# A change to a kernel

A Trainium2 kernel in raw Bass. Each change is traced through the code before it is run; then its result is given, and at the end why.

## The inputs

From the reference program:

~~~python
kernel_name = 'mk_xattn_seq_d1_seqx_r4_2725b1'
~~~

The reference program's inputs, by name, type and shape:

~~~text
x: float32 [32, 256, 256]
ctx_1024: float32 [32, 256, 256]
L0_xattn_W_qkv: float32 [768, 256]
L0_xattn_b_qkv: float32 [768]
L0_xattn_W_o: float32 [256, 256]
L0_xattn_b_o: float32 [256]
L0_xattn_ln_gamma: float32 [256]
L0_xattn_ln_beta: float32 [256]
~~~

## The kernel

This version passes the check below.

~~~python
from contextlib import ExitStack
import concourse.bass as bass
from concourse import mybir
F32 = mybir.dt.float32
F32R = mybir.dt.float32r
ALU = mybir.AluOpType
ACT = mybir.ActivationFunctionType
AX = mybir.AxisListType
P = 128
B = 32
S = 256
D = 256
H = 16
DK = D // H
KT = D // P
GROUPS = 4
GH = H // GROUPS
PAIRS = H // 2
MP = PAIRS // KT
HALF = 64
PARTS = 3 * DK
ROWS = PARTS + 2
EPS = 1e-5
SCALE = 1.0 / DK ** 0.5
BANKS = 3
SHARED = [
    (0, 0, "qk0", 1), (0, 1, "max_turn1", -1), (0, 2, "stack", 0, 6), (0, 3, "stack", 0, 7),
    (1, 0, "qk1", 1), (1, 1, "stack", 1, 0), (1, 2, "out_turn", -2, 0), (1, 2, "out_turn", -2, 1), (1, 3, "stack", 1, 1),
    (2, 0, "v", 0), (2, 1, "max_turn0", 0), (2, 1, "ctx_turn", -2), (2, 2, "stack", 1, 2), (2, 3, "stack", 1, 3),
    (3, 0, "out_proj", -2), (3, 1, "stack", 1, 4), (3, 3, "stack", 1, 5), (3, 3, "nothing", 0),
]
FIRST_SLOT, LAST_SLOT = -1, B + 2
LOOP_FROM, LOOP_TO = 4, B - 4
def live(batch):
    return not isinstance(batch, int) or 0 <= batch < B
def uses_at(g, i):
    return [(k, use) for k, use in enumerate(SHARED) if use[0] == g and use[1] == i]
def last_use(n, k):
    slot, k = n, k - BANKS
    while True:
        if k < 0:
            slot, k = slot - 1, k + len(SHARED)
        if isinstance(slot, int) and slot < FIRST_SLOT:
            return None
        if SHARED[k][2] != "nothing" and live(slot + SHARED[k][3]):
            return slot, SHARED[k]
        k -= BANKS
def wait(eng, sem, value):
    if not isinstance(value, int) or value > 0:
        eng.wait_ge(sem, value)
def slots(eng, slot):
    for n in range(FIRST_SLOT, LOOP_FROM):
        slot(n, n % 2)
    with eng.Fori(LOOP_FROM, LOOP_TO, 2) as n:
        slot(n, 0)
        slot(n + 1, 1)
    for n in range(LOOP_TO, LAST_SLOT + 1):
        slot(n, n % 2)
def xattn_kernel(nc, x_t, c_t, x, w, b_q_k, b_v, rows, select, ident_in, ones_rows_in, out):
    with ExitStack() as ctx:
        def sb(name, shape, dt=F32):
            return ctx.enter_context(nc.sbuf_tensor(name, shape, dt))
        def sem(name):
            return ctx.enter_context(nc.semaphore(name))
        w_raw = sb("w_raw", [P, KT, 4, D])
        w_hi = sb("w_hi", [P, KT, 4, D], F32R)
        w_lo = sb("w_lo", [P, KT, 4, D], F32R)
        sel_raw = sb("sel_raw", [P, 4, MP, P])
        sel = sb("sel", [P, 4, MP, P], F32R)
        bias_qk = sb("bias_qk", [P, 2 * KT])
        bias_v = sb("bias_v", [P, KT])
        bias_v_wide = sb("bias_v_wide", [P, KT, P])
        row_params = sb("row_params", [P, 3, D])
        bias_out = sb("bias_out", [P, D])
        ident = sb("ident", [P, P])
        ones_rows = sb("ones_rows", [P, 1])
        xc_raw = [sb(f"xc_raw{p}", [P, 2, KT, S]) for p in range(2)]
        xc_hi = [sb(f"xc_hi{p}", [P, 2, KT, S], F32R) for p in range(2)]
        xc_lo = [sb(f"xc_lo{p}", [P, 2, KT, S], F32R) for p in range(2)]
        qk_raw = [sb(f"qk_raw{m}", [P, 2, S]) for m in range(KT)]
        qk_hi = [sb(f"qk_hi{m}", [P, 2, S], F32R) for m in range(KT)]
        qk_lo = [sb(f"qk_lo{m}", [P, 2, S], F32R) for m in range(KT)]
        stack = [sb(f"stack{p}", [P, PAIRS, 2, S], F32R) for p in range(2)]
        v_ones = [sb(f"v_ones{p}", [P, KT, H, 2 * DK]) for p in range(2)]
        row_max = sb("row_max", [P, KT, 2, PAIRS])
        neg_max = [sb(f"neg_max{m}", [P, KT, 2, 2, MP]) for m in range(2)]
        neg_max_t = [sb(f"neg_max_t{m}", [4 * MP, S], F32R) for m in range(2)]
        probs = sb("probs", [P, 2 * GH, KT, S])
        ctx_t = [sb(f"ctx_t{p}", [P, GROUPS, S]) for p in range(2)]
        inv_sum = sb("inv_sum", [P, KT, H])
        context = sb("context", [P, KT, D])
        context_hi = sb("context_hi", [P, KT, S], F32R)
        context_lo = sb("context_lo", [P, KT, S], F32R)
        x_in = [sb(f"x_in{p}", [P, KT, D]) for p in range(2)]
        z = [sb(f"z{p}", [P, KT, D]) for p in range(2)]
        stats = sb("stats", [P, KT, 6])
        mean_var = [sb(f"mean_var{p}", [P, KT, 2]) for p in range(2)]
        log_var = sb("log_var", [P, KT])
        rstd = sb("rstd", [P, KT])
        eps_col = sb("eps_col", [P, 1])
        one_col = sb("one_col", [P, 1])
        normed = [sb(f"normed{p}", [P, KT, D]) for p in range(2)]
        max_dram = [nc.dram_tensor(f"max_dram{m}", [2, 2, MP * S], F32).ap() for m in range(2)]
        shared = [ctx.enter_context(nc.psum_tensor(f"shared{k}", [P, 512], F32)) for k in range(BANKS)]
        max_ps = [ctx.enter_context(nc.psum_tensor(f"max_ps{k}", [P, KT, S], F32)) for k in range(2)]
        score_ps = [ctx.enter_context(nc.psum_tensor(f"score_ps{k}", [P, KT, S], F32)) for k in range(2)]
        ctx_ps = ctx.enter_context(nc.psum_tensor("ctx_ps", [P, 512], F32))
        weights_in, consts_in, rows_in = sem("weights_in"), sem("consts_in"), sem("rows_in")
        weights_split, consts_done, ones_set = sem("weights_split"), sem("consts_done"), sem("ones_set")
        bias_prod, bias_out_done = sem("bias_prod"), sem("bias_out_done")
        xc_in = [sem(f"xc_in{p}") for p in range(2)]
        x_in_loaded = [sem(f"x_in_loaded{p}") for p in range(2)]
        xc_hi_done, xc_lo_done = sem("xc_hi_done"), sem("xc_lo_done")
        qk_full, qk_raw_done = sem("qk_full"), sem("qk_raw_done")
        stack_full, stack_done = sem("stack_full"), sem("stack_done")
        v_full, v_done = sem("v_full"), sem("v_done")
        max_t_full = [sem(f"max_t_full{m}") for m in range(2)]
        max_t_done = [sem(f"max_t_done{m}") for m in range(2)]
        out_turn_full, context_done = sem("out_turn_full"), sem("context_done")
        ctx_turn_full, context_lo_done = sem("ctx_turn_full"), sem("context_lo_done")
        out_full, z_done = sem("out_full"), sem("z_done")
        qk_hi_done, qk_lo_done = sem("qk_hi_done"), sem("qk_lo_done")
        max_full, max_done = sem("max_full"), sem("max_done")
        neg_hi_done, neg_lo_done = sem("neg_hi_done"), sem("neg_lo_done")
        max_out = [sem(f"max_out{m}") for m in range(2)]
        max_rows_in = [sem(f"max_rows_in{m}") for m in range(2)]
        score_full, exp_done = sem("score_full"), sem("exp_done")
        ctx_full, ctx_taken = sem("ctx_full"), sem("ctx_taken")
        inv_done, context_hi_done = sem("inv_done"), sem("context_hi_done")
        x_bias_done = sem("x_bias_done")
        stats_done, mean_var_done = sem("stats_done"), sem("mean_var_done")
        log_done, rstd_done = sem("log_done"), sem("rstd_done")
        norm_done, gamma_done, beta_done = sem("norm_done"), sem("gamma_done"), sem("beta_done")
        stored = [sem(f"stored{p}") for p in range(2)]
        block = ctx.enter_context(nc.Block())
        @block.sync
        def _(sp):
            def load_xc(b, par):
                wait(sp, xc_lo_done, 2 * (b - 1))
                sp.dma_start(xc_raw[par][:, 0], x_t[b].rearrange("(k p) s -> p k s", p=P)).then_inc(xc_in[par], 16)
                sp.dma_start(xc_raw[par][:, 1], c_t[b].rearrange("(k p) s -> p k s", p=P)).then_inc(xc_in[par], 16)
            def max_rows(b, par, half):
                wait(sp, max_t_done[half], b + 1)
                sp.dma_start(max_dram[half].rearrange("e a (j s) -> (e a j) s", s=S),
                             neg_max_t[half][:, :].bitcast(F32)).then_inc(max_out[half], 16)
                sp.wait_ge(max_out[half], 16 * (b + 1))
                for side in range(2):
                    row = HALF * side + PARTS
                    sp.dma_start(stack[par][row:row + 2, MP * half:MP * (half + 1), 0, :].bitcast(F32),
                                 max_dram[half][side].rearrange("a (j s) -> a j s", s=S)
                                 ).then_inc(max_rows_in[half], 16)
            def slot(n, par):
                if live(n - 1):
                    max_rows(n - 1, 1 - par, 1)
                if live(n + 3):
                    load_xc(n + 3, 1 - par)
                if live(n - 1):
                    wait(sp, z_done, n - 2)
                    sp.dma_start(x_in[1 - par][:, :, :], x[n - 1].rearrange("(t p) d -> p t d", p=P)
                                 ).then_inc(x_in_loaded[1 - par], 16)
                if live(n - 3):
                    wait(sp, beta_done, n - 2)
                    sp.dma_start(out[n - 3].rearrange("(t p) d -> p t d", p=P), normed[1 - par][:, :, :]
                                 ).then_inc(stored[1 - par], 16)
                if live(n):
                    max_rows(n, par, 0)
            sp.dma_start(w_raw[:, :, :, :], w.rearrange("(k p) a d -> p k a d", p=P)).then_inc(weights_in, 16)
            load_xc(0, 0)
            sp.dma_start(sel_raw[:, :, :, :], select).then_inc(consts_in, 16)
            sp.dma_start(bias_qk[:, :], b_q_k).then_inc(consts_in, 16)
            sp.dma_start(ones_rows[:, :], ones_rows_in).then_inc(consts_in, 16)
            load_xc(1, 1)
            sp.dma_start(bias_v[:, :], b_v).then_inc(rows_in, 16)
            sp.dma_start(row_params[:, :, :], rows.unsqueeze(0).broadcast_to([P, 3, D])).then_inc(rows_in, 16)
            sp.dma_start(ident[:, :], ident_in).then_inc(rows_in, 16)
            slots(sp, slot)
            for p in range(2):
                sp.wait_ge(stored[p], 16 * B // 2)
        @block.tensor
        def _(pe):
            def three_passes(dst, stationary, moving):
                terms = [(a, c, k) for k in range(KT) for a, c in ((0, 0), (1, 0), (0, 1))]
                for t, (a, c, k) in enumerate(terms):
                    mm = nc.tensor.matmul(dst, stationary[a](k), moving[c](k), start=t == 0, stop=t == len(terms) - 1)
                return mm
            def bank_read(n, k):
                last = last_use(n, k)
                if last is None:
                    return
                b, what = last[0] + last[1][3], last[1][2]
                if what in ("qk0", "qk1"):
                    pe.wait_ge(qk_raw_done, 2 * b + int(what[2]) + 1)
                elif what == "stack":
                    pe.wait_ge(stack_done, PAIRS * b + last[1][4] + 1)
                elif what == "v":
                    pe.wait_ge(v_done, b + 1)
                elif what in ("max_turn0", "max_turn1"):
                    pe.wait_ge(max_t_done[int(what[8])], b + 1)
                elif what == "out_turn":
                    pe.wait_ge(context_done, KT * b + last[1][4] + 1)
                elif what == "ctx_turn":
                    pe.wait_ge(context_lo_done, b + 1)
                else:
                    pe.wait_ge(z_done, b + 1)
            def shared_work(k, use, n, par):
                b, what = n + use[3], use[2]
                if what == "nothing" or not live(b):
                    return
                bp = (par + use[3]) % 2
                ps = shared[k % BANKS]
                if what in ("qk0", "qk1"):
                    m = int(what[2])
                    pe.wait_ge(xc_lo_done, 2 * (b + 1))
                    bank_read(n, k)
                    for a in range(2):
                        mm = three_passes(ps[:, a * S:(a + 1) * S],
                                          [lambda kt, a=a, t=t: t[:, kt, a, m * P:(m + 1) * P] for t in (w_hi, w_lo)],
                                          [lambda kt, a=a, t=t: t[bp][:, a, kt, :] for t in (xc_hi, xc_lo)])
                    mm.then_inc(qk_full, 1)
                elif what == "stack":
                    pair = use[4]
                    m, j = divmod(pair, MP)
                    pe.wait_ge(qk_lo_done, 2 * b + m + 1)
                    bank_read(n, k)
                    for a in range(2):
                        nc.tensor.matmul(ps[:, a * S:(a + 1) * S], sel[:, 2 * a, j, :], qk_hi[m][:, a, :],
                                         start=True, stop=False)
                        mm = nc.tensor.matmul(ps[:, a * S:(a + 1) * S], sel[:, 2 * a + 1, j, :], qk_lo[m][:, a, :],
                                              start=False, stop=True)
                    mm.then_inc(stack_full, 1)
                elif what == "v":
                    bank_read(n, k)
                    for t in range(KT):
                        mm = three_passes(ps[:, t * D:(t + 1) * D],
                                          [lambda kt, t=t, u=u: u[bp][:, 1, kt, t * P:(t + 1) * P] for u in (xc_hi, xc_lo)],
                                          [lambda kt, u=u: u[:, kt, 2, :] for u in (w_hi, w_lo)])
                    mm.then_inc(v_full, 1)
                elif what in ("max_turn0", "max_turn1"):
                    half = int(what[8])
                    pe.wait_ge(neg_lo_done, 2 * b + half + 1)
                    bank_read(n, k)
                    for t in range(KT):
                        mm = nc.tensor.transpose(ps[0:4 * MP, t * P:(t + 1) * P],
                                                 neg_max[half][:, t].rearrange("p e a j -> p (e a j)"), ident[:, :])
                    mm.then_inc(max_t_full[half], 1)
                elif what == "out_turn":
                    t = use[4]
                    pe.wait_ge(ctx_taken, GROUPS * (b + 1))
                    bank_read(n, k)
                    for g in range(GROUPS):
                        mm = nc.tensor.transpose(ps[:, g * P:(g + 1) * P], ctx_t[bp][:, g, t * P:(t + 1) * P], ident[:, :])
                    mm.then_inc(out_turn_full, 1)
                elif what == "ctx_turn":
                    pe.wait_ge(context_done, KT * (b + 1))
                    bank_read(n, k)
                    for k2 in range(KT):
                        for t in range(KT):
                            mm = nc.tensor.transpose(ps[:, k2 * S + t * P:k2 * S + (t + 1) * P],
                                                     context[:, t, k2 * P:(k2 + 1) * P], ident[:, :])
                    mm.then_inc(ctx_turn_full, 1)
                else:
                    pe.wait_ge(context_lo_done, b + 1)
                    bank_read(n, k)
                    for t in range(KT):
                        mm = three_passes(ps[:, t * D:(t + 1) * D],
                                          [lambda kt, t=t, u=u: u[:, kt, t * P:(t + 1) * P] for u in (context_hi, context_lo)],
                                          [lambda kt, u=u: u[:, kt, 3, :] for u in (w_hi, w_lo)])
                    mm.then_inc(out_full, 1)
            def slot(n, par):
                for g in range(GROUPS):
                    for i in range(GH):
                        c, pair, base = GH * g + i, 2 * g + i // 2, HALF * (i % 2)
                        if live(n):
                            if i % 2 == 0:
                                pe.wait_ge(stack_done, PAIRS * n + pair + 1)
                            wait(pe, max_done, H * n + c - 1)
                            for t in range(KT):
                                mm = nc.tensor.matmul(max_ps[c % 2][:, t, :],
                                                      stack[par][base:base + PARTS, pair, 0, t * P:(t + 1) * P],
                                                      stack[par][base:base + PARTS, pair, 1, :], start=True, stop=True)
                            mm.then_inc(max_full, 1)
                        if live(n - 1):
                            if g % 2 == 0 and i == 0:
                                pe.wait_ge(max_rows_in[g // 2], 32 * n)
                            wait(pe, exp_done, H * (n - 1) + c - 1)
                            for t in range(KT):
                                mm = nc.tensor.matmul(score_ps[c % 2][:, t, :],
                                                      stack[1 - par][base:base + ROWS, pair, 1, t * P:(t + 1) * P],
                                                      stack[1 - par][base:base + ROWS, pair, 0, :], start=True, stop=True)
                            mm.then_inc(score_full, 1)
                        if i == 1:
                            b, vg, bp = (n - 2, GROUPS - 1, par) if g == 0 else (n - 1, g - 1, 1 - par)
                            if live(b):
                                group = GROUPS * b + vg
                                pe.wait_ge(exp_done, GH * (group + 1))
                                pe.wait_ge(v_done, b + 1)
                                wait(pe, ctx_taken, group)
                                for t in range(KT):
                                    for j in range(GH):
                                        mm = nc.tensor.matmul(ctx_ps[32 * j:32 * j + 32, 0:S],
                                                              v_ones[bp][:, t, GH * vg + j, :],
                                                              probs[:, GH * (vg % 2) + j, t, :],
                                                              start=t == 0, stop=t == KT - 1)
                                mm.then_inc(ctx_full, 1)
                        for k, use in uses_at(g, i):
                            shared_work(k, use, n, par)
            pe.wait_ge(weights_split, 2)
            pe.wait_ge(consts_done, 2)
            for kt in range(KT):
                mm = nc.tensor.matmul(ctx_ps[:, 0:D], bias_v_wide[:, kt, :], w_raw[:, kt, 3, :],
                                      start=kt == 0, stop=kt == KT - 1)
            mm.then_inc(bias_prod, 1)
            slots(pe, slot)
        @block.scalar
        def _(act):
            def shared_read(k, use, n, par):
                b, what = n + use[3], use[2]
                if not live(b) or what in ("out_turn", "out_proj", "nothing"):
                    return
                bp = (par + use[3]) % 2
                ps = shared[k % BANKS]
                if what in ("qk0", "qk1"):
                    m = int(what[2])
                    act.wait_ge(qk_full, 2 * b + m + 1)
                    wait(act, qk_lo_done, 2 * b + m - 1)
                    nc.scalar.activation(qk_raw[m][:, 0, :], ps[:, 0:S], ACT.Identity, bias=bias_qk[:, 2 * m:2 * m + 1])
                    nc.scalar.activation(qk_raw[m][:, 1, :], ps[:, S:2 * S], ACT.Identity,
                                         bias=bias_qk[:, 2 * m + 1:2 * m + 2]).then_inc(qk_raw_done, 1)
                elif what == "stack":
                    act.wait_ge(stack_full, PAIRS * b + use[4] + 1)
                    nc.scalar.activation(stack[bp][:, use[4], :, :].rearrange("p a s -> p (a s)"), ps[:, :], ACT.Identity,
                                         bias=ones_rows[:, 0:1]).then_inc(stack_done, 1)
                elif what == "v":
                    act.wait_ge(v_full, b + 1)
                    nc.scalar.copy(v_ones[bp][:, :, :, 0:DK].rearrange("p t h d -> p (t h) d"),
                                   ps[:, :].rearrange("p (h d) -> p h d", d=DK)).then_inc(v_done, 1)
                elif what in ("max_turn0", "max_turn1"):
                    half = int(what[8])
                    act.wait_ge(max_t_full[half], b + 1)
                    wait(act, max_out[half], 16 * b)
                    nc.scalar.copy(neg_max_t[half][:, :], ps[0:4 * MP, 0:S]).then_inc(max_t_done[half], 1)
                else:
                    act.wait_ge(ctx_turn_full, b + 1)
                    nc.scalar.copy(context_hi[:, :, :].rearrange("p k s -> p (k s)"), ps[:, :]).then_inc(context_hi_done, 1)
            def slot(n, par):
                for g in range(GROUPS):
                    for i in range(GH):
                        c = GH * g + i
                        if live(n - 1):
                            act.wait_ge(score_full, H * (n - 1) + c + 1)
                            nc.scalar.activation(probs[:, GH * (g % 2) + i, :, :], score_ps[c % 2][:, :, :], ACT.Exp,
                                                 scale=SCALE).then_inc(exp_done, 1)
                        for k, use in uses_at(g, i):
                            shared_read(k, use, n, par)
                        if i == 2:
                            b, vg, bp = (n - 2, GROUPS - 1, par) if g == 0 else (n - 1, g - 1, 1 - par)
                            if live(b):
                                act.wait_ge(ctx_full, GROUPS * b + vg + 1)
                                nc.scalar.copy(ctx_t[bp][:, vg, :], ctx_ps[:, 0:S]).then_inc(ctx_taken, 1)
                        if (g, i) == (0, 1) and live(n - 3):
                            act.wait_ge(mean_var_done, KT * (n - 2))
                            wait(act, norm_done, KT * (n - 3))
                            nc.scalar.activation(log_var[:, :], mean_var[1 - par][:, :, 1], ACT.Ln,
                                                 bias=eps_col[:, 0:1]).then_inc(log_done, 1)
                            act.wait_ge(log_done, n - 2)
                            nc.scalar.activation(rstd[:, :], log_var[:, :], ACT.Exp, scale=-0.5).then_inc(rstd_done, 1)
            nc.scalar.preload_act_table_set("natural_log_exp_and_others")
            act.wait_ge(consts_in, 48)
            act.wait_ge(ones_set, 3)
            slots(act, slot)
        @block.vector
        def _(dve):
            def negate(n, half):
                hi, lo = neg_max[half][:, :, :, 0, :], neg_max[half][:, :, :, 1, :]
                top = row_max[:, :, :, MP * half:MP * (half + 1)]
                dve.wait_ge(max_done, H * n + H // 2 * (half + 1))
                nc.vector.tensor_scalar(hi.bitcast(F32R), top, -1.0, None, ALU.mult).then_inc(neg_hi_done, 1)
                dve.wait_ge(neg_hi_done, 2 * n + half + 1)
                nc.vector.scalar_tensor_tensor(out=lo, in0=top, scalar=-1.0, in1=hi, op0=ALU.mult,
                                               op1=ALU.subtract).then_inc(neg_lo_done, 1)
            def divide(b, bank_of):
                for t in range(KT):
                    dve.wait_ge(out_turn_full, KT * b + t + 1)
                    heads = shared[bank_of[t]][:, :].rearrange("p (h c) -> p h c", c=2 * DK)
                    nc.vector.reciprocal(inv_sum[:, t, :], heads[:, :, DK]).then_inc(inv_done, 1)
                for t in range(KT):
                    heads = shared[bank_of[t]][:, :].rearrange("p (h c) -> p h c", c=2 * DK)
                    dve.wait_ge(inv_done, KT * b + t + 1)
                    nc.vector.tensor_tensor(context[:, t, :].rearrange("p (h d) -> p h d", d=DK), heads[:, :, 0:DK],
                                            inv_sum[:, t, :].unsqueeze(2).broadcast_to([P, H, DK]),
                                            ALU.mult).then_inc(context_done, 1)
            banks = {use[2:]: k % BANKS for k, use in enumerate(SHARED)}
            def slot(n, par):
                for g in range(GROUPS):
                    for i in range(GH):
                        c = GH * g + i
                        if (g, i) == (3, 2) and live(n - 2):
                            dve.wait_ge(stats_done, KT * (n - 1))
                        if live(n):
                            dve.wait_ge(max_full, H * n + c + 1)
                            nc.vector.tensor_reduce(row_max[:, :, i % 2, 2 * g + i // 2], max_ps[c % 2][:, :, :], AX.X,
                                                    ALU.max).then_inc(max_done, 1)
                            if (g, i) in ((1, 3), (3, 3)):
                                negate(n, g // 2)
                        b = n - 2
                        if not live(b):
                            continue
                        if (g, i) == (1, 2):
                            divide(b, [banks["out_turn", -2, t] for t in range(KT)])
                        elif (g, i) == (2, 2):
                            dve.wait_ge(context_hi_done, b + 1)
                            nc.vector.tensor_tensor(context_lo[:, :, :].rearrange("p k s -> p (k s)"),
                                                    shared[banks["ctx_turn", -2]][:, :],
                                                    context_hi[:, :, :].rearrange("p k s -> p (k s)"),
                                                    ALU.subtract).then_inc(context_lo_done, 1)
                        elif (g, i) == (3, 1):
                            dve.wait_ge(out_full, b + 1)
                            dve.wait_ge(x_bias_done, b + 1)
                            wait(dve, norm_done, KT * (b - 1))
                            nc.vector.tensor_tensor(z[par][:, :, :].rearrange("p t d -> p (t d)"),
                                                    shared[banks["out_proj", -2]][:, :],
                                                    x_in[par][:, :, :].rearrange("p t d -> p (t d)"),
                                                    ALU.add).then_inc(z_done, 1)
                            dve.wait_ge(z_done, b + 1)
                            for t in range(KT):
                                nc.vector.bn_stats(stats[:, t, :], z[par][:, t, :]).then_inc(stats_done, 1)
                        elif (g, i) == (3, 2):
                            for t in range(KT):
                                nc.vector.bn_aggr(mean_var[par][:, t, :], stats[:, t, :]).then_inc(mean_var_done, 1)
            dve.wait_ge(weights_in, 16)
            nc.vector.tensor_copy(w_hi[:, :, :, :], w_raw[:, :, :, :]).then_inc(weights_split, 1)
            dve.wait_ge(weights_split, 1)
            nc.vector.tensor_tensor(w_lo[:, :, :, :], w_raw[:, :, :, :], w_hi[:, :, :, :],
                                    ALU.subtract).then_inc(weights_split, 1)
            dve.wait_ge(consts_in, 48)
            nc.vector.tensor_copy(sel[:, :, :, :], sel_raw[:, :, :, :]).then_inc(consts_done, 1)
            dve.wait_ge(rows_in, 48)
            nc.vector.tensor_copy(bias_v_wide[:, :, :], bias_v[:, :].unsqueeze(2).broadcast_to([P, KT, P])
                                  ).then_inc(consts_done, 1)
            dve.wait_ge(bias_prod, 1)
            nc.vector.tensor_tensor(bias_out[:, :], ctx_ps[:, 0:D], row_params[:, 0, :],
                                    ALU.add).then_inc(bias_out_done, 1)
            slots(dve, slot)
        @block.gpsimd
        def _(pool):
            def split_xc(b, bp, a):
                wait(pool, xc_in[bp], 16 * (b - bp) + 32)
                if a == 1:
                    wait(pool, v_full, b - 1)
                nc.gpsimd.tensor_tensor(xc_hi[bp][:, a], xc_raw[bp][:, a],
                                        one_col[:, :].unsqueeze(2).broadcast_to([P, KT, S]),
                                        ALU.mult).then_inc(xc_hi_done, 1)
                pool.wait_ge(xc_hi_done, 2 * b + a + 1)
                nc.gpsimd.tensor_tensor(xc_lo[bp][:, a], xc_raw[bp][:, a], xc_hi[bp][:, a],
                                        ALU.subtract).then_inc(xc_lo_done, 1)
            def split_qk(b, m):
                wait(pool, qk_raw_done, 2 * b + m + 1)
                nc.gpsimd.tensor_tensor(qk_hi[m][:, :, :], qk_raw[m][:, :, :],
                                        one_col[:, :].unsqueeze(2).broadcast_to([P, 2, S]),
                                        ALU.mult).then_inc(qk_hi_done, 1)
                pool.wait_ge(qk_hi_done, 2 * b + m + 1)
                nc.gpsimd.tensor_tensor(qk_lo[m][:, :, :], qk_raw[m][:, :, :], qk_hi[m][:, :, :],
                                        ALU.subtract).then_inc(qk_lo_done, 1)
            def slot(n, par):
                if live(n + 1):
                    split_qk(n + 1, 0)
                if live(n - 2):
                    pool.wait_ge(x_in_loaded[par], 8 * (n - 2 - par) + 16)
                    nc.gpsimd.tensor_tensor(x_in[par][:, :, :], x_in[par][:, :, :],
                                            bias_out[:, :].unsqueeze(1).broadcast_to([P, KT, D]),
                                            ALU.add).then_inc(x_bias_done, 1)
                if live(n + 2):
                    split_xc(n + 2, par, 0)
                if live(n - 3):
                    pool.wait_ge(rstd_done, n - 2)
                    wait(pool, stored[1 - par], 8 * (n - 3 - (1 - par)))
                if live(n + 1):
                    split_qk(n + 1, 1)
                if live(n - 3):
                    b, bp = n - 3, 1 - par
                    for t in range(KT):
                        nc.gpsimd.tensor_scalar(normed[bp][:, t, :], z[bp][:, t, :], mean_var[bp][:, t, 0:1],
                                                rstd[:, t:t + 1], ALU.subtract, ALU.mult).then_inc(norm_done, 1)
                    pool.wait_ge(norm_done, KT * (b + 1))
                    nc.gpsimd.tensor_tensor(normed[bp][:, :, :], normed[bp][:, :, :],
                                            row_params[:, 1, :].unsqueeze(1).broadcast_to([P, KT, D]),
                                            ALU.mult).then_inc(gamma_done, 1)
                    pool.wait_ge(gamma_done, b + 1)
                    nc.gpsimd.tensor_tensor(normed[bp][:, :, :], normed[bp][:, :, :],
                                            row_params[:, 2, :].unsqueeze(1).broadcast_to([P, KT, D]),
                                            ALU.add).then_inc(beta_done, 1)
                if live(n + 2):
                    split_xc(n + 2, par, 1)
            for p in range(2):
                nc.gpsimd.memset(v_ones[p][:, :, :, :], 1.0).then_inc(ones_set, 1)
            nc.gpsimd.memset(eps_col[:, :], EPS).then_inc(ones_set, 1)
            nc.gpsimd.memset(one_col[:, :], 1.0).then_inc(ones_set, 1)
            pool.wait_ge(ones_set, 4)
            for a in range(2):
                split_xc(0, 0, a)
            pool.wait_ge(bias_out_done, 1)
            slots(pool, slot)
def kernel(x, ctx_1024, L0_xattn_W_qkv, L0_xattn_b_qkv, L0_xattn_W_o, L0_xattn_b_o, L0_xattn_ln_gamma, L0_xattn_ln_beta):
    import numpy as np
    from concourse import bacc
    from concourse.bass_utils import run_bass_kernel_spmd
    x, c = np.asarray(x), np.asarray(ctx_1024)
    w_qkv, w_o = np.asarray(L0_xattn_W_qkv), np.asarray(L0_xattn_W_o)
    b_qkv = np.asarray(L0_xattn_b_qkv)
    order = np.arange(D).reshape(KT, MP, 2, DK).transpose(0, 2, 1, 3).reshape(D)
    w = np.stack([w_qkv[:D][order].T, w_qkv[D:2 * D][order].T, w_qkv[2 * D:].T, w_o.T], axis=1)
    b_q_k = np.stack([b_qkv[a * D:(a + 1) * D][order][m * P:(m + 1) * P] for m in range(KT) for a in range(2)], axis=1)
    select = np.zeros((P, 4, MP, P), np.float32)
    for kind, places in enumerate(((0, 2), (1,), (0, 1), (2,))):
        for side in range(2):
            for j in range(MP):
                for place in places:
                    for d in range(DK):
                        select[HALF * side + DK * j + d, kind, j, HALF * side + DK * place + d] = 1
    ones_rows = np.zeros((P, 1), np.float32)
    for side in range(2):
        ones_rows[HALF * side + PARTS:HALF * side + ROWS] = 1
    arrays = {
        "x_t": x.transpose(0, 2, 1), "c_t": c.transpose(0, 2, 1), "x": x, "w": w, "b_q_k": b_q_k, "b_v": b_qkv[2 * D:].reshape(KT, P).T,
        "rows": np.stack([np.asarray(L0_xattn_b_o), np.asarray(L0_xattn_ln_gamma), np.asarray(L0_xattn_ln_beta)]),
        "select": select, "ident": np.eye(P, dtype=np.float32), "ones_rows": ones_rows,
    }
    arrays = {f"in_{name}": np.ascontiguousarray(a) for name, a in arrays.items()}
    nc = bacc.Bacc("TRN2", target_bir_lowering=False, num_devices=1)
    args = [nc.dram_tensor(name, a.shape, mybir.dt.from_np(a.dtype), kind="ExternalInput").ap() for name, a in arrays.items()]
    args.append(nc.dram_tensor("out", (B, S, D), F32, kind="ExternalOutput").ap())
    xattn_kernel(nc, *args)
    return run_bass_kernel_spmd(nc, [arrays], core_ids=[0]).results[0]["out"]
~~~

## The check

Each version is built for the chip and then run in the instruction-level simulator with its race detector on. The run must end, and the outputs must be finite and agree with the reference within bounds. A version can fail by a data race, a semaphore race, a deadlock, NaN or inf, wrong values, a read of memory that it has not written, or a refusal by the build. The simulator fills memory that was never written with NaN and refuses most reads of bytes that still belong to an earlier tile. The race detector takes semaphore waits and drains, with what follows from them, as order. Queue order serves between TensorE's matmuls and transposes, except in the row-tile case below; on another engine it does not order a compute instruction's write after an earlier compute instruction's read, whatever the distance. It also counts as data races, when nothing orders them, two engines on one PSUM bank and 32-partition quadrant, reads included; two matmuls from different row tiles of one tiling mode into one bank and quadrant; and two Pool instructions in which different Q7 cores both read or both write the same 16 partitions, the cores being counted from each operand's start partition. A wait on an engine's compute instruction covers its earlier compute instructions. Most reads of SBUF or PSUM bytes last written under another tensor's name are refused, padding included.

## Change 1, to the kernel above

~~~diff
--- before.py
+++ after.py
@@ -65,8 +65,8 @@
         w_raw = sb("w_raw", [P, KT, 4, D])
         w_hi = sb("w_hi", [P, KT, 4, D], F32R)
         w_lo = sb("w_lo", [P, KT, 4, D], F32R)
-        sel_raw = sb("sel_raw", [P, 4, MP, P])
-        sel = sb("sel", [P, 4, MP, P], F32R)
+        sel_raw = sb("sel_raw", [P, 2, 2, 2, P])
+        sel = sb("sel", [P, 2, 2, 2, P], F32R)
         bias_qk = sb("bias_qk", [P, 2 * KT])
         bias_v = sb("bias_v", [P, KT])
         bias_v_wide = sb("bias_v_wide", [P, KT, P])
@@ -78,8 +78,7 @@
         xc_hi = [sb(f"xc_hi{p}", [P, 2, KT, S], F32R) for p in range(2)]
         xc_lo = [sb(f"xc_lo{p}", [P, 2, KT, S], F32R) for p in range(2)]
         qk_raw = [sb(f"qk_raw{m}", [P, 2, S]) for m in range(KT)]
-        qk_hi = [sb(f"qk_hi{m}", [P, 2, S], F32R) for m in range(KT)]
-        qk_lo = [sb(f"qk_lo{m}", [P, 2, S], F32R) for m in range(KT)]
+        qk_parts = [[sb(f"qk_parts{m}{f}", [P, 2, S], F32R) for f in range(2)] for m in range(KT)]
         stack = [sb(f"stack{p}", [P, PAIRS, 2, S], F32R) for p in range(2)]
         v_ones = [sb(f"v_ones{p}", [P, KT, H, 2 * DK]) for p in range(2)]
         row_max = sb("row_max", [P, KT, 2, PAIRS])
@@ -166,7 +165,7 @@
                     max_rows(n, par, 0)
             sp.dma_start(w_raw[:, :, :, :], w.rearrange("(k p) a d -> p k a d", p=P)).then_inc(weights_in, 16)
             load_xc(0, 0)
-            sp.dma_start(sel_raw[:, :, :, :], select).then_inc(consts_in, 16)
+            sp.dma_start(sel_raw[:, :, :, :, :], select).then_inc(consts_in, 16)
             sp.dma_start(bias_qk[:, :], b_q_k).then_inc(consts_in, 16)
             sp.dma_start(ones_rows[:, :], ones_rows_in).then_inc(consts_in, 16)
             load_xc(1, 1)
@@ -219,14 +218,12 @@
                     mm.then_inc(qk_full, 1)
                 elif what == "stack":
                     pair = use[4]
-                    m, j = divmod(pair, MP)
-                    pe.wait_ge(qk_lo_done, 2 * b + m + 1)
+                    m, f, j = pair // MP, pair // 2 % 2, pair % 2
+                    pe.wait_ge(qk_lo_done, 4 * b + 2 * m + f + 1)
                     bank_read(n, k)
                     for a in range(2):
-                        nc.tensor.matmul(ps[:, a * S:(a + 1) * S], sel[:, 2 * a, j, :], qk_hi[m][:, a, :],
-                                         start=True, stop=False)
-                        mm = nc.tensor.matmul(ps[:, a * S:(a + 1) * S], sel[:, 2 * a + 1, j, :], qk_lo[m][:, a, :],
-                                              start=False, stop=True)
+                        mm = nc.tensor.matmul(ps[:, a * S:(a + 1) * S], sel[:, f, a, j, :], qk_parts[m][f][:, a, :],
+                                              start=True, stop=True)
                     mm.then_inc(stack_full, 1)
                 elif what == "v":
                     bank_read(n, k)
@@ -322,7 +319,6 @@
                 if what in ("qk0", "qk1"):
                     m = int(what[2])
                     act.wait_ge(qk_full, 2 * b + m + 1)
-                    wait(act, qk_lo_done, 2 * b + m - 1)
                     nc.scalar.activation(qk_raw[m][:, 0, :], ps[:, 0:S], ACT.Identity, bias=bias_qk[:, 2 * m:2 * m + 1])
                     nc.scalar.activation(qk_raw[m][:, 1, :], ps[:, S:2 * S], ACT.Identity,
                                          bias=bias_qk[:, 2 * m + 1:2 * m + 2]).then_inc(qk_raw_done, 1)
@@ -389,6 +385,13 @@
                     nc.vector.tensor_tensor(context[:, t, :].rearrange("p (h d) -> p h d", d=DK), heads[:, :, 0:DK],
                                             inv_sum[:, t, :].unsqueeze(2).broadcast_to([P, H, DK]),
                                             ALU.mult).then_inc(context_done, 1)
+            def split_qk_lo(b, m):
+                for f in range(2):
+                    rows, others = slice(HALF * f, HALF * (f + 1)), slice(HALF * (1 - f), HALF * (2 - f))
+                    dve.wait_ge(qk_hi_done, 4 * b + 2 * m + f + 1)
+                    nc.vector.tensor_tensor(qk_parts[m][f][others, :, :], qk_raw[m][rows, :, :],
+                                            qk_parts[m][f][rows, :, :], ALU.subtract).then_inc(qk_lo_done, 1)
+            QK_LO_AT = [(0, 3), (2, 0)]
             banks = {use[2:]: k % BANKS for k, use in enumerate(SHARED)}
             def slot(n, par):
                 for g in range(GROUPS):
@@ -402,6 +405,8 @@
                                                     ALU.max).then_inc(max_done, 1)
                             if (g, i) in ((1, 3), (3, 3)):
                                 negate(n, g // 2)
+                        if (g, i) in QK_LO_AT and live(n + 1):
+                            split_qk_lo(n + 1, QK_LO_AT.index((g, i)))
                         b = n - 2
                         if not live(b):
                             continue
@@ -433,7 +438,7 @@
             nc.vector.tensor_tensor(w_lo[:, :, :, :], w_raw[:, :, :, :], w_hi[:, :, :, :],
                                     ALU.subtract).then_inc(weights_split, 1)
             dve.wait_ge(consts_in, 48)
-            nc.vector.tensor_copy(sel[:, :, :, :], sel_raw[:, :, :, :]).then_inc(consts_done, 1)
+            nc.vector.tensor_copy(sel[:, :, :, :, :], sel_raw[:, :, :, :, :]).then_inc(consts_done, 1)
             dve.wait_ge(rows_in, 48)
             nc.vector.tensor_copy(bias_v_wide[:, :, :], bias_v[:, :].unsqueeze(2).broadcast_to([P, KT, P])
                                   ).then_inc(consts_done, 1)
@@ -453,17 +458,17 @@
                 pool.wait_ge(xc_hi_done, 2 * b + a + 1)
                 nc.gpsimd.tensor_tensor(xc_lo[bp][:, a], xc_raw[bp][:, a], xc_hi[bp][:, a],
                                         ALU.subtract).then_inc(xc_lo_done, 1)
-            def split_qk(b, m):
-                wait(pool, qk_raw_done, 2 * b + m + 1)
-                nc.gpsimd.tensor_tensor(qk_hi[m][:, :, :], qk_raw[m][:, :, :],
-                                        one_col[:, :].unsqueeze(2).broadcast_to([P, 2, S]),
-                                        ALU.mult).then_inc(qk_hi_done, 1)
-                pool.wait_ge(qk_hi_done, 2 * b + m + 1)
-                nc.gpsimd.tensor_tensor(qk_lo[m][:, :, :], qk_raw[m][:, :, :], qk_hi[m][:, :, :],
-                                        ALU.subtract).then_inc(qk_lo_done, 1)
+            def split_qk_hi(b, m):
+                for f in range(2):
+                    rows = slice(HALF * f, HALF * (f + 1))
+                    if f == 0:
+                        wait(pool, qk_raw_done, 2 * b + m + 1)
+                    nc.gpsimd.tensor_tensor(qk_parts[m][f][rows, :, :], qk_raw[m][rows, :, :],
+                                            one_col[rows, :].unsqueeze(2).broadcast_to([HALF, 2, S]),
+                                            ALU.mult).then_inc(qk_hi_done, 1)
             def slot(n, par):
                 if live(n + 1):
-                    split_qk(n + 1, 0)
+                    split_qk_hi(n + 1, 0)
                 if live(n - 2):
                     pool.wait_ge(x_in_loaded[par], 8 * (n - 2 - par) + 16)
                     nc.gpsimd.tensor_tensor(x_in[par][:, :, :], x_in[par][:, :, :],
@@ -475,7 +480,7 @@
                     pool.wait_ge(rstd_done, n - 2)
                     wait(pool, stored[1 - par], 8 * (n - 3 - (1 - par)))
                 if live(n + 1):
-                    split_qk(n + 1, 1)
+                    split_qk_hi(n + 1, 1)
                 if live(n - 3):
                     b, bp = n - 3, 1 - par
                     for t in range(KT):
@@ -507,16 +512,18 @@
     x, c = np.asarray(x), np.asarray(ctx_1024)
     w_qkv, w_o = np.asarray(L0_xattn_W_qkv), np.asarray(L0_xattn_W_o)
     b_qkv = np.asarray(L0_xattn_b_qkv)
-    order = np.arange(D).reshape(KT, MP, 2, DK).transpose(0, 2, 1, 3).reshape(D)
-    w = np.stack([w_qkv[:D][order].T, w_qkv[D:2 * D][order].T, w_qkv[2 * D:].T, w_o.T], axis=1)
-    b_q_k = np.stack([b_qkv[a * D:(a + 1) * D][order][m * P:(m + 1) * P] for m in range(KT) for a in range(2)], axis=1)
-    select = np.zeros((P, 4, MP, P), np.float32)
-    for kind, places in enumerate(((0, 2), (1,), (0, 1), (2,))):
-        for side in range(2):
-            for j in range(MP):
-                for place in places:
+    w = np.stack([w_qkv[:D].T, w_qkv[D:2 * D].T, w_qkv[2 * D:].T, w_o.T], axis=1)
+    b_q_k = np.stack([b_qkv[a * D:(a + 1) * D][m * P:(m + 1) * P] for m in range(KT) for a in range(2)], axis=1)
+    select = np.zeros((P, 2, 2, 2, P), np.float32)
+    for a, (hi_places, lo_place) in enumerate((((0, 2), 1), ((0, 1), 2))):
+        for f in range(2):
+            for j in range(2):
+                for side in range(2):
                     for d in range(DK):
-                        select[HALF * side + DK * j + d, kind, j, HALF * side + DK * place + d] = 1
+                        feature = 2 * DK * j + DK * side + d
+                        for place in hi_places:
+                            select[HALF * f + feature, f, a, j, HALF * side + DK * place + d] = 1
+                        select[HALF * (1 - f) + feature, f, a, j, HALF * side + DK * lo_place + d] = 1
     ones_rows = np.zeros((P, 1), np.float32)
     for side in range(2):
         ones_rows[HALF * side + PARTS:HALF * side + ROWS] = 1
~~~

### Trace

1. The hunks.
- `sel_raw`, `sel` become [P, 2, 2, 2, P], half the size.
- `qk_hi`, `qk_lo` are replaced by four `qk_parts[m][f]`, each [P, 2, S] F32R, the same bytes in total.
- The `sel_raw` DMA takes five dims.
- PE "stack": indices m, f, j; wait `qk_lo_done >= 4b+2m+f+1`; one matmul per `a`, start and stop both set.
- ACT "qk": `wait(act, qk_lo_done, 2*b+m-1)` is removed.
- DVE: new `split_qk_lo`, called at (0,3) for m=0 and (2,0) for m=1, batch n+1; `sel` copy takes five dims.
- Pool: `split_qk` becomes `split_qk_hi`, two 64-partition multiplies; `qk_hi_done` rises 4 per batch.
- Host: `order` dropped, `select` rebuilt.

2. Counts. Pool raises `qk_hi_done` in the order (m,f) = (0,0),(0,1),(1,0),(1,1); the DVE waits 4b+2m+f+1: 1..4 for b=0, 125..128 for b=31. `qk_lo_done` follows the same order. PE pairs 0,1 wait 4b+1, pairs 2,3 wait 4b+2, pairs 4,5 wait 4b+3, pairs 6,7 wait 4b+4. Each semaphore has one incrementing engine, and the counts meet.

3. Values. `qk_parts[m][f]` holds hi of features 128m+64f..+63 on rows 64f.., lo on the other half. Pair = 4m+2f+j; head 2·pair+side starts at feature 128m+64f+32j+16·side, equal to `feature = 2*DK*j + DK*side + d` inside half f. Query places are hi, lo, hi; key places hi, hi, lo. The product is hi·hi + lo·hi + hi·lo, the intended three-term split. The matmul reads all 128 partitions: Pool writes one half, the DVE the other, and the DVE write follows `qk_hi_done`, so PE's single wait covers both.

4. Operands. The DVE subtract has both SBUF inputs on `rows`, same start partition (0 or 64), output at 64 or 0. The Trainium skill's page "VectorE: DVE Perf Modes" names as hazard and as refusal two inputs starting in different quadrants; the output start is not in that condition. Both inputs match. Whether the builder limits a shifted 64-partition output, the Trainium skill does not say.

5. Pool cores. The check counts cores from each operand's start partition, and flags two Pool instructions in which different cores both read or both write the same 16 partitions. The f=1 multiply starts at partition 64, so cores 0-3 serve partitions 64-127. It reads `one_col[64:128, :]`. `split_xc` reads `one_col[:, :]` from partition 0, where cores 4-7 serve 64-127. Are they ordered?
- Prologue `split_xc(0,0,a)`: each multiply is followed by `pool.wait_ge(xc_hi_done, 2b+a+1)`, so it has completed before any later Pool instruction.
- Slot n: `split_qk_hi(n+1, 0)` f=1, then the `x_in` add, then `split_xc(n+2, par, 0)`. At n=-1: f=1 multiply, then `split_xc(1, 1, 0)` after `wait(pool, xc_in[1], 32)`. That wait is on sync's DMAs of batch 1, issued in the sync prologue after `wait(sp, xc_lo_done, 0)`, which is skipped. Pool never waits on `qk_hi_done` any more; the removed `split_qk` held that wait.
- So the f=1 multiply of (b=0, m=0) and the multiply of `split_xc(1,1,0)` both read `one_col` partitions 64-127, with cores 0-3 and 4-7, and no wait lies between them. If the rule is about the same bytes, `one_col` meets it; if about partitions only, `xc_raw` meets it too. The Trainium skill's page "GPSIMD Engine Reference" states that consecutive Pool instructions are no barrier between cores. This is a reported race in slot -1.
- The f=0 and f=1 multiplies touch partitions 0-63 and 64-127, disjoint, so they do not conflict with each other.

6. The removed ACT wait. ACT rewrites `qk_raw[m]` for batch b; readers for b-1 are Pool hi and now DVE lo. ACT waits `qk_full >= 2b+m+1`.
- m=0: PE issues qk0(b) at slot b-1, (0,0). In slot b-2 PE ran stacks 0, 1 after `qk_lo_done >= 4(b-1)+1` and 2, 3 after 4(b-1)+2. That covers both DVE reads of `qk_raw[0]`, and through `qk_hi_done` both Pool reads. Ordered.
- m=1: qk1(b) is at slot b-1, (1,0). Before it, at (0,2),(0,3) of the same slot, stacks 6, 7 of batch b-1 waited 4(b-1)+4. Closed by that PE wait; for b=1 it is 4.

7. Rewrite of `qk_parts`. Pool writes hi(b, m) after `qk_raw_done >= 2b+m+1`, after `qk_full`, whose matmul follows the stack matmuls of b-1 for that m on PE: pairs 0-3 in slot b-2, pairs 4,5 in slot b-2, pairs 6,7 at (0,2),(0,3) of slot b-1, before qk1 at (1,0). A wait on a PE instruction covers its earlier ones. The DVE's read of the hi half for b-1 precedes through `qk_lo_done`. The f=1 write follows the same Pool wait. The DVE lo write follows `qk_hi_done`, hence the same chain.

8. Deadlock. DVE at (0,3) of slot n waits hi(n+1,0), which needs ACT's qk0 at (0,0), which needs PE's (0,0), which needs `xc_lo_done >= 2(n+2)` from Pool's slot n-1. PE's first use of the lo is at (1,1). PE's max matmul c=5 there needs `max_done` through c=3, issued before the split. For m=1: Pool waits `rstd_done >= n-2` first; ACT makes it at (0,1) from `mean_var_done` of the previous slot. qk1 is on ACT at (1,0); the DVE splits at (2,0); PE needs it at (3,1). Pool's `x_in_loaded` wait depends on sync's slot n-1, which needs `max_t_done[1]` of batch n-2 from slot n-1. Nothing PE does before (1,0) needs the DVE past (2,0). No cycle appears. In slot -1 the split call stands above the `continue`, so it runs.

9. PSUM. Each stack matmul sets start and writes its own 256 columns with nothing accumulated, so clearing the bank's bits loses nothing. `bank_read` waits are unchanged.

10. Weighing. Counts, layout, buffer reuse and the removed ACT wait all close on printed lines. The open finding is step 5: the half-height Pool multiply starting at partition 64 reads `one_col` 64-127 with cores 0-3 while the next `split_xc` multiply reads them with cores 4-7, and Pool no longer waits on `qk_hi_done`. It is present on every schedule from slot -1. A build refusal of the shifted DVE output is a lesser possibility. The forecast is a data race.

Verdict before the run: it fails with a data race (chance of passing: 22 in 100).

### Result

The version failed with a data race.

~~~text
RaceCondition: Serialization hazard (Pool instruction with Q7 core 0 reading SBUF partitions 64-79 then Pool instruction with Q7 core 4 reading SBUF partitions 64-79): the earlier instruction is Pool instruction #15 and engine Pool is only synchronized with Pool instructions through #13 when the current instruction issues; two Q7 cores both reading, or both writing, the same 16 SBUF partitions at the same time can corrupt data and hang the Pool engine (seen on trn2 hardware). Make the Pool engine wait for the earlier instruction's completion before it issues the current one.
Earlier instruction:
I-4941 :  PL TensorTensor out=[dt.float32r@qk_parts01_set+32768:[[512, 64], [1, 512]]] in=[dt.float32@qk_raw0_set+32768:[[512, 64], [1, 512]], dt.float32@one_col_set+64:[[1, 64], [0, 2], [0, 256]]] op=AluOpType.mult  update:S[qk_hi_done]++1
Current instruction:
I-4943 :  PL TensorTensor wait:S[xc_in1]>=32 out=[dt.float32r@xc_hi1_set:[[1024, 128], [1, 512]]] in=[dt.float32@xc_raw1_set:[[1024, 128], [1, 512]], dt.float32@one_col_set:[[1, 128], [0, 2], [0, 256]]] op=AluOpType.mult  update:S[xc_hi_done]++1
~~~

## Trying a fix

Step 5 found it: #15 is the f=1 multiply reading `one_col` 64-79 with core 0; the `xc_hi1` multiply uses core 4, with Pool synchronized only through #13. Full-height multiplies align cores, also after the unwaited `xc_lo` subtract before m=1; `split_qk_lo` then overwrites the spare half.

~~~diff
--- before.py
+++ after.py
@@ -461,9 +461,8 @@
             def split_qk_hi(b, m):
                 for f in range(2):
-                    rows = slice(HALF * f, HALF * (f + 1))
                     if f == 0:
                         wait(pool, qk_raw_done, 2 * b + m + 1)
-                    nc.gpsimd.tensor_tensor(qk_parts[m][f][rows, :, :], qk_raw[m][rows, :, :],
-                                            one_col[rows, :].unsqueeze(2).broadcast_to([HALF, 2, S]),
+                    nc.gpsimd.tensor_tensor(qk_parts[m][f][:, :, :], qk_raw[m][:, :, :],
+                                            one_col[:, :].unsqueeze(2).broadcast_to([P, 2, S]),
                                             ALU.mult).then_inc(qk_hi_done, 1)
             def slot(n, par):
~~~

Every Pool operand now starts at partition 0, so each core keeps its own 16 partitions. Pool's extra half is overwritten by the DVE only after `qk_hi_done` for the same f, and PE reads after `qk_lo_done`. The next batch's Pool write follows PE's stack reads through `qk_full` and `qk_raw_done`. Counts and space are unchanged. What remains is a fault hidden behind the first, in the shifted DVE output, the removed ACT wait or the values. Chance of passing: 85 in 100.

The patched version passed the check.

The pass confirms that aligned cores clear the race and that nothing else stopped the patched version, which was not run on a chip. The patch cures the fault and adds no wait. It gives up the half-height Pool multiply: each spare half is written, then overwritten by the DVE. Another mend, not run here, is waits round the f=1 multiplies, including one for the earlier `xc_lo` subtract before m=1. No run tested that `xc_lo` pair alone.

## Why change 1 failed

The check supplies the deciding rule: Q7 cores are counted from each operand's start partition, and two Pool instructions in which different cores both read, or both write, the same 16 partitions need a wait or an explicit drain between them. Before the change every Pool operand started at partition 0, so each partition always had the same core.

The message says such a pair can corrupt data and hang Pool on trn2.

The trace in hindsight. The forecast was right, and step 5 decided it: it named the pair, the cores and the missing wait. The message speaks of the same 16 SBUF partitions, which settles that step's question of bytes against partitions in favour of partitions. Step 4 left the shifted 64-partition DVE output open; the build accepted it already in the failing version. The patched version keeps that output, the removed ACT wait and the new counts, so the conclusions of steps 2, 3, 6, 7 and 8 that bear on them hold in the simulator.

To carry over. When a change gives a Pool operand a start partition that differs from other Pool operands' starts, count the cores of each operand from its own start. Where different cores of two Pool instructions both read or both write the same 16 partitions, look for a wait, direct or through other engines, or an explicit drain, that lets the later one issue only after the earlier one has completed, however many instructions stand between them.
